# A change to a kernel

A Trainium2 kernel in raw Bass. Each change is traced through the code before it is run; then its result is given, and at the end why.

## The inputs

From the reference program:

~~~python
kernel_name = 'mk_gnn_resnorm_d2_gnn_r8_a479c0'
~~~

The reference program's inputs, by name, type and shape:

~~~text
x: float32 [1024, 768]
src: int32 [16384]
dst: int32 [16384]
L0_gnn_W1: float32 [768, 6144]
L0_gnn_a_src1: float32 [8, 768]
L0_gnn_a_dst1: float32 [8, 768]
L0_gnn_b1: float32 [6144]
L0_gnn_W2: float32 [6144, 768]
L0_gnn_a_src2: float32 [1, 768]
L0_gnn_a_dst2: float32 [1, 768]
L0_gnn_b2: float32 [768]
L1_gnn_W1: float32 [768, 768]
L1_gnn_b1: float32 [768]
L1_gnn_W2: float32 [768, 768]
L1_gnn_b2: float32 [768]
~~~

## The kernel

This version passes the check below. Parts that the changes do not touch are left out, as marked.

~~~python
import concourse.bass as bass
from concourse import mybir
from contextlib import ExitStack
F32 = mybir.dt.float32
F32R = mybir.dt.float32r
BF16 = mybir.dt.bfloat16
F16 = mybir.dt.float16
I16 = mybir.dt.int16
I32 = mybir.dt.int32
ALU = mybir.AluOpType
ACT = mybir.ActivationFunctionType
AX = mybir.AxisListType
P = 128
N = 1024
NB = N // P
# ... lines 16 to 18 left out
H = 8
E = 16384
ET = E // P
HALF = N // 2
# ... lines 23 to 32 left out
def split_products(nc, out, stationary, moving, first, last, grouped=True):
    (sh, sl), (mh, ml) = stationary, moving
    nc.tensor.matmul(out, sh, mh, start=first, stop=False, skip_group_check=not grouped)
    nc.tensor.matmul(out, sh, ml, start=False, stop=False, skip_group_check=not grouped)
    return nc.tensor.matmul(out, sl, mh, start=False, stop=last, skip_group_check=not grouped)
def gnn_resnorm(nc, x, src, dst, gat_w1, gat_a_src1, gat_a_dst1, gat_b1, gat_w2, gat_a_src2, gat_a_dst2, gat_b2,
                gcn_w1, gcn_b1, gcn_w2, gcn_b2, out):
    ctx = ExitStack()
    def sem(name):
        return nc.alloc_semaphore(name=name)
    with ctx:
        place = [SBUF_FROM]
        def sb(name, shape, dt, at=place):
            size = 2 if dt in (BF16, F16, I16) else 4
# ... lines 47 to 52 left out
        countT = sb("countT", [P, NB, N], I16)
# ... lines 54 to 66 left out
        banks = [psum[:, 512 * i:512 * (i + 1)] for i in range(8)]
# ... lines 68 to 75 left out
        def put(name, offset, shape, dt):
            size = 2 if dt in (BF16, F16, I16) else 4
            for n in shape[1:]:
                size *= n
            assert FREE + offset + size <= SBUF_TO, name
            return nc.alloc_sbuf_tensor_at(name, shape, dt, offset=FREE + offset)
        sxh = put("sxh", 0, [P, NB, D], F32R)
        sxl = put("sxl", 24576, [P, NB, D], F32R)
        cl = put("cl", 49152, [P, NB, HALF], F32R)
        ch = put("ch", 73792, [P, NB, HALF], F32R)
        x1 = put("x1", 139328, [P, NB, D], F32)
# ... lines 87 to 97 stand in the diff
    countT, ident, ones, ones_r = t["countT"], t["ident"], t["ones"], t["ones_r"]
    src_logit, src_logit02, dst_logit, bias1 = t["src_logit"], t["src_logit02"], t["dst_logit"], t["bias1"]
    dinv, gcn_bias1, many_i, a2_cols = t["dinv"], t["gcn_bias1"], t["many_i"], t["a2_cols"]
    logits_d, expo_d, dinv_d, mask_d, h2_d, h_d = (t[n] for n in ("logits_d", "expo_d", "dinv_d", "mask_d", "h2_d", "h_d"))
    x, gat_w1, gat_w2 = t["x"], t["gat_w1"], t["gat_w2"]
    logits2_d, x1_d = t["logits2_d"], t["x1_d"]
    x1, sxh, sxl, ch = t["x1"], t["sxh"], t["sxl"], t["ch"]
    xTh = put("xTh", 0, [P, FB, N], F32R)
# ... lines 106 to 114 left out
    a_bc = [put(f"a_bc{i}", 157696 + 4096 * i, [P, 2, CW], F32) for i in range(2)]
    staged = [put(f"staged{i}", 165888 + 2048 * i, [P, NB, P], BF16) for i in range(2)]
    lane_sums = put("lane_sums", 169984, [P, N], F32)
    ident_b = put("ident_b", 179200, [P, P], BF16)
    mask_late = put("mask_late", 174080, [P, 2, N], BF16)
    hot_key = [put("hot_key0", 86016, [P, SLOTS, NB * WD], BF16), put("hot_key1", 165888, [P, SLOTS, NB * WD], BF16)]
    hot_low = [put("hot_low0", 96256, [P, P, SLOTS], BF16), put("hot_low1", 176128, [P, P, SLOTS], BF16)]
    xr = put("xr", 102400, [P, NB, D], F32)
# ... lines 123 to 129 stand in the diff
    lane_i = put("lane_i", early + 9216, [P, NB * WD], I32)
    pair_i = put("pair_i", early + 11264, [NW, P], I32)
    win_i = put("win_i", early + 11776, [P, NW], I32)
    touchT = put("touchT", early + 12288, [NW, 2, P], F32)
    late = 184320
    key_f = put("key_f", late, [P, 2, P], F32)
    keyT = put("keyT", 182784, [P, 2 * P], F32)
# ... lines 137 to 144 stand in the diff
    range_i = put("range_i", late + 5376, [NW, 2], I32)
    small = 190464
    logit_parts = put("logit_parts", small, [P, NB, H, 2, 2], F32)
    logitT = put("logitT", small + 1024, [2 * NB, P], F32)
    dinvT = put("dinvT", small + 1536, [NB, P], F32)
    top = put("top", small + 2048, [P, HNB], F32)
    expo = put("expo", small + 2080, [P, 2, HNB], F32)
    deg = put("deg", small + 2176, [P, NB], F32)
# ... lines 153 to 196 left out
    moments = put("moments1", 100032, [P, NB, 2], F32)
    root = put("root1", 100096, [P, NB], F32)
    shift = put("shift1", 100128, [P, NB], F32)
    mask2 = put("mask2", 120832, [P, NB, N], BF16)
    a2_turned = [put("a2_turned0", 24576, [P, D], F32), put("a2_turned1", 12288, [P, D], F32)]
    turned = put("turned", 28672, [P, 2, HALF], F32)
    edges_in, rows_ready, const_g, const_v, const_c = (sem(n) for n in ("edges_in", "rows_ready", "const_g", "const_v", "const_c"))
    x_in = [sem(f"x_in{i}") for i in range(2)]
# ... lines 205 to 212 stand in the diff
    staged_done, staged_turned, deg_sum, mask_done = sem("staged_done"), sem("staged_turned"), sem("deg_sum"), sem("mask_done")
    mask_out = [sem(f"mask_out{i}") for i in range(2)]
    deg_step, root_done, dinv_done = sem("deg_step"), sem("root_done"), sem("dinv_done")
    dinvT_full, dinvT_done, dinv_out, many_full, many_done = (sem(n) for n in ("dinvT_full", "dinvT_done", "dinv_out", "many_full", "many_done"))
    w_in = [sem(f"w_in{i}") for i in range(2)]
    a_in = [sem(f"a_in{i}") for i in range(2)]
    w_hi, w0_lo, w_lo = sem("w_hi"), sem("w0_lo"), sem("w_lo")
    main_full, main_hi, main_lo, part_sum = sem("main_full"), sem("main_hi"), sem("main_lo"), sem("part_sum")
# ... lines 221 to 241 left out
    conv_sync, conv_gpsimd, conv_scalar, conv_vector, conv_tensor = graph_convolution(
        nc, put, banks, t, list(hot_ready + hot_free), agg_full, x1_normed, x1_out, sx_hi, sx_lo, bank_free, c_hi, c_loops)
# ... lines 244 to 250 left out
    def rest(c):
        return banks[3 * (c // 2) + 1][:, (c % 2) * REST:(c % 2 + 1) * REST]
    def row_parts(c):
        return ((0, 0, D),) if c % 2 == 0 else ((0, REST, CW), (CW, 0, REST))
    LOGITS2 = [(b, 0) for b in range(HNB)] + [(b, 1) for b in range(HNB)] + [(HNB, 0), (HNB + 1, 0), (HNB, 1), (HNB + 1, 1)] + \
              [(NB - 2, 0), (NB - 1, 0), (NB - 2, 1), (NB - 1, 1)]
    def logits2_by(b, k):
        return LOGITS2.index((b, k)) + 1
# ... lines 259 to 267 stand in the diff
    TURN_AT = {(4, 4): 0, (9, 2): 1, (10, 4): 2}
    TURNED_AT = {(4, 5): 0, (9, 3): 1, (10, 6): 2}
    SAVE_AT = {(4, 7): 0, (9, 5): 1, (11, 0): 2}
    SUMS_AT = [(5, 2), (5, 6), (6, 2), (6, 6)]
    DEG_PARTS = len(SUMS_AT)
    EXPONENTS_AT = [(7, 1), (8, 1), (10, 5)]
    def segments(q):
# ... lines 275 to 282 left out
            parts_before.append(parts_before[-1] + 2 * len(segments(q)))
    def mask_of(b):
        return mask[:, b, :] if b < HNB else mask_late[:, b % 2, :]
    def saved_steps(engine, g):
        q = ((g + 1) * P - 1) // CW
        for i in range(4):
            engine.wait_ge(h_saved[i], 16 * (2 * q + 2))
# ... lines 290 to 296 stand in the diff
            def load_weights(q):
                sp.dma_start(wr[q % 2][:, :, :], gat_w1[:, q * CW:(q + 1) * CW].rearrange("(f p) c -> p f c", p=P)).then_inc(w_in[q % 2], 16)
            def load_vectors(q):
                for k, name in enumerate(("gat_a_src1", "gat_a_dst1")):
                    sp.dma_start(a_bc[q % 2][:, k, :], t[name].rearrange("h c -> (h c)")[q * CW:(q + 1) * CW].partition_broadcast(P)).then_inc(a_in[q % 2], 16)
            def save_mask(b):
                sp.wait_ge(mask_done, 2 * b + 2)
# ... lines 304 to 330 left out
            sp.dma_start(edge_i[:, 0, :], t["src"].rearrange("(t p) -> t p", p=P)).then_inc(edges_in, 16)
            sp.dma_start(edge_i[:, 1, :], t["dst"].rearrange("(t p) -> t p", p=P)).then_inc(edges_in, 16)
# ... lines 333 to 339 left out
            for q in range(QN):
                for b in range(NB):
# ... lines 342 to 369 left out
                    if (q, b) == (5, 1):
                        sp.wait_ge(count_out, NW)
# ... lines 372 to 456 left out
            conv_sync(sp)
        @block.gpsimd
        def _(pool):
            nc.gpsimd.iota(lane_i[:, :], pattern=[[1, NB * WD]], base=0, channel_multiplier=0).then_inc(const_g, 1)
            nc.gpsimd.iota(pair_i[:, :], pattern=[[1, EP], [0, 2]], base=0, channel_multiplier=0).then_inc(const_g, 1)
            nc.gpsimd.iota(win_i[:, :], pattern=[[WD, NW]], base=0, channel_multiplier=0).then_inc(const_g, 1)
            nc.gpsimd.memset(ident[:, :], 0.0).then_inc(const_g, 1)
# ... lines 464 to 471 stand in the diff
                        pool.sem_clear(done)
                for b in (2 * (q - QM), 2 * (q - QM) + 1):
                    if 0 <= b < NB:
                        if b >= 2:
                            pool.wait_ge(staged_turned, b - 1)
                        nc.gpsimd.tensor_copy(staged[b % 2][:, :, :], countT[:, :, b * P:(b + 1) * P]).then_inc(staged_done, 1)
                i = (q + 1) % 2
                for f in range(FB):
                    pool.wait_ge(w_hi, FB * (q + 1) + f + 1)
                    nc.gpsimd.tensor_tensor(wl[i][:, f, :], wr[i][:, f, :], wh[i][:, f, :].bitcast(F32), ALU.subtract).then_inc(w_lo, 1)
# ... lines 482 to 491 left out
        def _(act):
            def weights_high(q, f):
                act.wait_ge(w_in[q % 2], 16 * (q // 2 + 1))
                nc.scalar.copy(wh[q % 2][:, f, :], wr[q % 2][:, f, :]).then_inc(w_hi, 1)
            def x_high(g):
                act.wait_ge(x_turned, g + 1)
                nc.scalar.copy(xTh[:, g % FB, (g // FB) * HALF:(g // FB + 1) * HALF], x_bank(g)[:, :]).then_inc(x_hi, 1)
# ... lines 499 to 503 left out
            nc.scalar.copy(key16[:, 0:P], banks[5][:, 0:P]).then_inc(key_out, 1)
            act.wait_ge(cols_full, 1)
            nc.scalar.copy(ident_b[:, :], ident[:, :]).then_inc(cols_done, 1)
            nc.scalar.copy(bias1[:, :], banks[4][:, 0:H * FB]).then_inc(cols_done, 1)
            nc.scalar.copy(a2_cols[:, :, :], banks[4][:, 256:256 + 2 * FB].rearrange("p (k c) -> p c k", k=2)).then_inc(cols_done, 1)
            nc.scalar.copy(gcn_bias1[:, :], banks[4][:, 256 + 2 * FB:256 + 3 * FB]).then_inc(cols_done, 1)
            for g in range(FB):
                if g == 0:
                    act.wait_ge(key_made, 2)
                x_high(g)
            for f in range(FB):
# ... lines 515 to 521 stand in the diff
                    act.wait_ge(h_saved[n % 4], 16 * (n // 4))
                nc.scalar.copy(st[n % 4][:, :, 0, :], banks[n % 6][:, :].rearrange("p (g c) -> p g c", g=4)).then_inc(main_hi, 1)
            def exponentials(v, i):
                if i == 0:
                    act.wait_ge(expo_in, 16 * (v + 1))
                if v * NB + i >= 2:
                    act.wait_ge(p_full, v * NB + i - 1)
                h = v % H
                nc.scalar.activation(e1[:, i % 2, :], expo_bc[:, 0, :], ACT.Exp, bias=src_logit[:, h, i:i + 1])
                nc.scalar.activation(e2[:, i % 2, :], expo_bc[:, 1, :], ACT.Exp, bias=src_logit02[:, h, i:i + 1]).then_inc(e_done, 1)
            def weight_high(v, i):
# ... lines 533 to 537 left out
                nc.scalar.copy(ph[v % 2][:, i, :], pf[:, i % 2, :]).then_inc(p_hi, 1)
            for q in range(QN):
                for b in range(NB):
# ... lines 541 to 551 left out
                    if q * NB + b in COUNT_AFTER:
                        count_leaves(COUNT_AFTER[q * NB + b])
# ... lines 554 to 571 left out
                    if (q, b) == (10, 2):
                        act.wait_ge(dinvT_full, 1)
                        nc.scalar.copy(dinvT[:, :], banks[7][0:NB, 0:P]).then_inc(dinvT_done, 1)
            weight_high(0, NB - 1)
            def second_high(g):
# ... lines 577 to 581 left out
                nc.scalar.copy(w2h[:, g % 3, :], w2r[:, g % 3, :]).then_inc(w2_hi, 1)
# ... lines 583 to 594 left out
            def leave_direct(c):
                nc.scalar.copy(rows[c // 2][:, c % 2, 0:CW], direct(c)[:, :]).then_inc(rows_out, 1)
            def leave_turned():
                for j in range(2):
                    for i in range(2):
                        nc.scalar.copy(rows[i][:, :, CW + j * P:CW + (j + 1) * P],
                                       banks[1 + 3 * j][:, 2 * i * P:(2 * i + 2) * P].rearrange("p (c n) -> p c n", c=2)).then_inc(rows_out, 1)
            def leave_rest(i):
                act.wait_ge(rows_turned, 1)
                nc.scalar.copy(rows[i][:, :, CW:D], banks[1 + 3 * i][:, :].rearrange("p (c f) -> p c f", c=2)).then_inc(rows_out, 1)
            def sum_high(v):
# ... lines 606 to 610 left out
                nc.scalar.copy(psum_h[:, :], psum_rows[:, :]).then_inc(sum_hi, 1)
            def early_high(b):
                act.wait_ge(h2_in[b // 2], 16)
                nc.scalar.copy(gh[0][:, b, 0:D], h2r[:, b, :]).then_inc(g_hi, 1)
# ... lines 615 to 692 left out
            def late_high(c):
                for to, at, n in row_parts(c):
                    last = nc.scalar.copy(gh[1][:, c, to:to + n], block_rows(c)[:, at:at + n])
# ... lines 696 to 708 left out
            for j in range(2):
                nc.scalar.copy(turned[:, j, :], banks[1 + 3 * j][:, :]).then_inc(rows_out, 1)
# ... lines 711 to 719 left out
            for c in (2, 3):
                for to, at, n in row_parts(c):
                    last = nc.scalar.copy(h2_late[:, c - 2, to:to + n], block_rows(c)[:, at:at + n])
                last.then_inc(late_out, 1)
            act.wait_ge(top2_sum, NB + HNB)
            nc.scalar.copy(logit_row[1][:, :], banks[6][:, :]).then_inc(row_out, 1)
            act.wait_ge(expo2_step, 7)
            for half in range(2):
                for i in range(NB + 1):
                    if i < NB:
                        if half == 1 and i == 0:
                            for k in range(2):
                                act.wait_ge(expo2_full, 3 + k)
                                nc.scalar.copy(expo_row[:, k, :], banks[7 - k][:, :]).then_inc(row_out, 1)
                            act.wait_ge(row_out, 3)
                        exponentials2(half, i)
                    if half == 1 and i == NB:
                        act.wait_ge(agg_full, HNB)
                        for j in range(NB):
                            counts_high(nc, ch, countT, 0, j).then_inc(c_hi, 1)
                    if i >= 1:
# ... lines 741 to 743 left out
                        nc.scalar.copy(p2h[half][:, i - 1, :], pfb[:, (i - 1) % 2, :]).then_inc(p_hi, 1)
# ... lines 745 to 753 left out
        def _(dve):
            nc.vector.memset(zero_b[:, :], 0.0).then_inc(hot_free[0], SLOTS)
            nc.vector.memset(ones[:, :], 1.0).then_inc(const_c, 1)
            dve.wait_ge(const_c, 1)
            nc.vector.tensor_copy(ones_r[:, :], ones[:, :]).then_inc(hot_free[1], SLOTS)
            nc.vector.memset(unlinked[:, :], -NOT_LINKED).then_inc(const_c, 1)
            nc.vector.memset(minus_one[:, :], -1.0).then_inc(const_c, 1)
            dve.wait_ge(const_g, 3)
            nc.vector.tensor_copy(lane[:, :], lane_i[:, :]).then_inc(const_v, 1)
            nc.vector.tensor_copy(upto[:, :], pair_i[:, :]).then_inc(const_v, 1)
            nc.vector.tensor_copy(win_f[:, :], win_i[:, :]).then_inc(const_v, 1)
            dve.wait_ge(const_v, 3)
            nc.vector.tensor_scalar(upto_end[:, :], upto[:, :], -1.0, float(EP), ALU.mult, ALU.add).then_inc(const_v, 1)
            dve.wait_ge(const_v, 4)
# ... lines 768 to 775 stand in the diff
            dve.wait_ge(key_int, 3)
            nc.vector.tensor_tensor(parts_i[:, 0, 0, :], parts_i[:, 0, 0, :], parts_i[:, 0, 1, :], ALU.add).then_inc(key_int, 1)
            dve.wait_ge(key_int, 5)
            nc.vector.tensor_tensor(key_f[:, 0, :], parts_i[:, 0, 0, :], parts_i[:, 1, 0, :], ALU.add).then_inc(key_made, 1)
            nc.vector.tensor_reduce(span[:, 0:1], edge_i[:, 1, :], AX.X, ALU.min).then_inc(span_done, 1)
            nc.vector.tensor_reduce(span[:, 1:2], edge_i[:, 1, :], AX.X, ALU.max).then_inc(span_done, 1)
            dve.wait_ge(span_done, 2)
            nc.vector.tensor_scalar(touch[:, 0, :], win_f[:, :], span[:, 0:1], float(-WD), ALU.subtract, ALU.is_gt).then_inc(span_done, 1)
            nc.vector.tensor_scalar(touch[:, 1, :], win_f[:, :], span[:, 1:2], None, ALU.is_le).then_inc(span_done, 1)
# ... lines 785 to 787 left out
            nc.vector.tensor_copy(keyT[:, 0:P], banks[6][:, 0:P]).then_inc(low_out, 1)
            dve.wait_ge(touch_full, 1)
            dve.wait_ge(const_v, 5)
            nc.vector.tensor_tensor(touchT[:, 0, :], banks[7][0:NW, 0:P], upto_end[0:NW, :], ALU.mult).then_inc(range_done, 1)
            nc.vector.tensor_tensor(touchT[:, 1, :], banks[7][0:NW, 0:P], upto[0:NW, :], ALU.mult).then_inc(range_done, 1)
# ... lines 793 to 796 left out
            nc.vector.tensor_scalar(range_f[:, 0:1], range_f[:, 0:1], FIRM / 2 + 1.0, -1.0, ALU.max, ALU.mult).then_inc(range_done, 1)
            dve.wait_ge(range_done, 5)
            nc.vector.tensor_scalar(range_f[:, 2:3], range_f[:, 0:1], float(EP), None, ALU.add).then_inc(range_done, 1)
            dve.wait_ge(range_done, 6)
            nc.vector.tensor_scalar(range_f[:, 3:4], range_f[:, 1:2], range_f[:, 2:3], FIRM / 2 + 1.0, ALU.subtract, ALU.max).then_inc(range_done, 1)
            dve.wait_ge(range_done, 7)
            nc.vector.tensor_scalar(range_f[:, 2:3], range_f[:, 2:3], 2.0, None, ALU.mult).then_inc(range_done, 1)
            dve.wait_ge(range_done, 8)
            nc.vector.tensor_copy(range_i[:, :], range_f[:, 2:4]).then_inc(range_done, 1)
            def x_low(g):
# ... lines 807 to 832 stand in the diff
                dve.wait_ge(w_hi, f + 1)
                nc.vector.tensor_tensor(wl[0][:, f, :], wr[0][:, f, :], wh[0][:, f, :].bitcast(F32), ALU.subtract).then_inc(w0_lo, 1)
            dve.wait_ge(range_done, 9)
            dve.wait_ge(low_out, 1)
            dve.wait_ge(key_out, 1)
            dve.wait_ge(lanes_made, 1)
            def logit_parts_of(q, b):
# ... lines 840 to 860 left out
            def logits_turned(m, bank):
# ... lines 862 to 864 left out
                nc.vector.tensor_copy(logitT[:, :], bank[0:2 * NB, 0:P]).then_inc(logitT_done, 1)
            def exponents(v, to):
# ... lines 867 to 872 left out
                for c in range(HNB):
                    if v * HNB + c:
                        dve.wait_ge(top_sum, v * HNB + c)
                    nc.vector.tensor_tensor_reduce(out=to, in0=row_bc[:, :], in1=mask[:, c, :], scale=1.0, scalar=LOWEST,
                                                   op0=ALU.subtract, op1=ALU.max, accum_out=top[:, c:c + 1]).then_inc(top_sum, 1)
# ... lines 878 to 886 left out
                nc.vector.tensor_tensor(expo[:, 0, :], ad, top[:, :], ALU.subtract).then_inc(expo_step, 1)
                nc.vector.scalar_tensor_tensor(out=expo[:, 1, :], in0=ad, scalar=SLOPE, in1=top[:, :], op0=ALU.mult, op1=ALU.subtract).then_inc(expo_step, 1)
            def weights(v, i):
# ... lines 890 to 897 left out
                nc.vector.scalar_tensor_tensor(out=pf[:, i % 2, :], in0=e1[:, i % 2, :], scalar=1.0,
                                               in1=countT[:, i, half * HALF:(half + 1) * HALF], op0=ALU.min, op1=ALU.mult).then_inc(p_full, 1)
            def weight_low(v, i):
                dve.wait_ge(p_hi, v * NB + i + 1)
                nc.vector.tensor_tensor(pl[v % 2][:, i, :], pf[:, i % 2, :], ph[v % 2][:, i, :].bitcast(F32), ALU.subtract).then_inc(p_lo, 1)
# ... lines 903 to 913 left out
            def sum_low(v):
                dve.wait_ge(sum_hi, v + 1)
                nc.vector.tensor_tensor(psum_l[:, :], psum_rows[:, :], psum_h[:, :].bitcast(F32), ALU.subtract).then_inc(sum_lo, 1)
            def second_low(g):
                dve.wait_ge(w2_hi, g + 1)
                nc.vector.tensor_tensor(w2l[:, g % 3, :], w2r[:, g % 3, :], w2h[:, g % 3, :].bitcast(F32), ALU.subtract).then_inc(w2_lo, 1)
            def inverse(v, bank):
# ... lines 921 to 923 left out
                nc.vector.reciprocal(rden[:, :], bank[:, :]).then_inc(rden_done, 1)
            for q in range(QN):
                for b in range(NB):
                    n = q * NB + b
                    logit_parts_of(q, b)
                    nc.vector.tensor_tensor(st[n % 4][:, :, 1, :], banks[n % 6][:, :].rearrange("p (g c) -> p g c", g=4),
                                            st[n % 4][:, :, 0, :].bitcast(F32), ALU.subtract).then_inc(main_lo, 1)
                    if q % 3 == 2 and b == NB - 1 and q < QN - 1:
                        logits_of(q // 3)
# ... lines 933 to 944 stand in the diff
                        dve.wait_ge(count_out, NW)
                        ts = slice(SUMS_AT.index((q, b)) * N // DEG_PARTS, (SUMS_AT.index((q, b)) + 1) * N // DEG_PARTS)
                        nc.vector.tensor_reduce(lane_sums[:, ts], countT[:, :, ts].rearrange("p s n -> p n s"), AX.X, ALU.add).then_inc(deg_sum, 1)
                    if (q, b) == (9, 5):
                        dve.wait_ge(deg_sum, DEG_PARTS + 1)
                        nc.vector.tensor_scalar(deg[:, :], banks[7][:, 0:NB], 1.0, None, ALU.add).then_inc(deg_step, 1)
                        dve.wait_ge(deg_step, 1)
# ... lines 952 to 989 left out
            def head_low(g):
                dve.wait_ge(h_hi, g + 1)
                nc.vector.scalar_tensor_tensor(out=hl[:, g % 3, :], in0=he[:, g % 2, :], scalar=1.0, in1=hh[:, g % 3, :].bitcast(F32),
                                               op0=ALU.subtract, op1=ALU.subtract).then_inc(h_lo, 1)
# ... lines 994 to 1021 left out
            def row_low(b):
# ... lines 1023 to 1032 left out
                for to, at, n in parts:
                    last = nc.vector.tensor_tensor(gl[b // HNB][:, b % HNB, to:to + n], row[:, at:at + n],
                                                   gh[b // HNB][:, b % HNB, to:to + n].bitcast(F32), ALU.subtract)
                last.then_inc(g_lo, 1)
            def top_of_early(b):
# ... lines 1038 to 1043 left out
                nc.vector.tensor_tensor_reduce(out=junk2[b % 2][:, 0:HALF], in0=logit_row[0][:, :], in1=mask2[:, b, 0:HALF], scale=1.0, scalar=LOWEST,
                                               op0=ALU.subtract, op1=ALU.max, accum_out=top_early[:, b:b + 1]).then_inc(top2_sum, 1)
            def top_of_all(b):
# ... lines 1047 to 1056 left out
                nc.vector.tensor_tensor_reduce(out=junk2[b % 2][:, 0:HALF], in0=row, in1=mask2[:, b, HALF:N], scale=1.0, scalar=LOWEST,
                                               op0=ALU.subtract, op1=ALU.max, accum_out=top2[:, b:b + 1]).then_inc(top2_sum, 1)
            def exponents2(half):
# ... lines 1060 to 1070 left out
                nc.vector.tensor_tensor(expo2[:, half, 0, :], ad, top2[:, bs], ALU.subtract).then_inc(expo2_step, 1)
                nc.vector.scalar_tensor_tensor(out=expo2[:, half, 1, :], in0=ad, scalar=SLOPE, in1=top2[:, bs], op0=ALU.mult, op1=ALU.subtract).then_inc(expo2_step, 1)
# ... lines 1073 to 1187 left out
            def weights2(half, i):
# ... lines 1189 to 1196 left out
                nc.vector.scalar_tensor_tensor(out=pfb[:, i % 2, :], in0=e1b[:, i % 2, :], scalar=1.0,
                                               in1=countT[:, i, half * HALF:(half + 1) * HALF], op0=ALU.min, op1=ALU.mult).then_inc(p_full, 1)
            def weight_low2(half, i):
                dve.wait_ge(p_hi, LATER + half * NB + i + 1)
                nc.vector.tensor_tensor(p2l[half][:, i, :], pfb[:, i % 2, :], p2h[half][:, i, :].bitcast(F32), ALU.subtract).then_inc(p_lo, 1)
            def bank_out(b):
# ... lines 1203 to 1209 left out
                for i, bank in enumerate((left, right)):
                    cs = slice(i * HC, (i + 1) * HC)
                    nc.vector.scalar_tensor_tensor(out=x1[:, b, cs], in0=bank[:, 0:HC], scalar=rden2[:, b:b + 1], in1=x1[:, b, cs],
# ... lines 1213 to 1228 left out
            def scaled_low(b):
                dve.wait_ge(sx_hi, b + 1)
                nc.vector.scalar_tensor_tensor(out=sxl[:, b, :], in0=x1[:, b, :], scalar=dinv[:, b:b + 1], in1=sxh[:, b, :].bitcast(F32),
                                               op0=ALU.mult, op1=ALU.subtract).then_inc(sx_lo, 1)
# ... lines 1233 to 1277 left out
            for c in range(HNB):
                loops_high(nc, ch, countT, ident, 0, c).then_inc(c_loops, 1)
# ... lines 1280 to 1289 left out
        def _(pe):
# ... lines 1291 to 1295 left out
            nc.tensor.transpose(banks[7][0:NW, 0:P], touch[:, 0, :], ident[:, :]).then_inc(touch_full, 1)
# ... lines 1297 to 1302 left out
            def turn_x(g):
# ... lines 1304 to 1313 left out
                if g >= FB + 4:
                    pe.wait_ge(x_lo, g - 3)
                for j in range(4):
                    last = nc.tensor.matmul(x_bank(g)[:, j * P:(j + 1) * P], xr[:, 4 * half + j, f * P:(f + 1) * P], ident[:, :],
                                            start=(j == 0), stop=(j == 3), is_transpose=True, skip_group_check=True)
                last.then_inc(x_turned, 1)
            def count(w, pairs):
# ... lines 1321 to 1337 stand in the diff
            pe.wait_ge(x_lo, FB)
            pe.wait_ge(w_hi, FB)
            for q in range(QN):
                if q >= 1:
                    pe.wait_ge(w_lo, FB * q)
                for b in range(NB):
                    n = q * NB + b
                    if n == 4:
# ... lines 1346 to 1353 left out
                        for f in range(FB):
                            pe.wait_ge(w0_lo, f + 1)
                            last = nc.tensor.matmul(banks[0][:, :], xTh[:, f, bs], wl[0][:, f, :], start=False, stop=(f == FB - 1))
                    for f in range(FB) if n else ():
                        last = split_products(nc, banks[n % 6][:, :], (xTh[:, f, bs], xTl[:, f, bs]), (wh[q % 2][:, f, :], wl[q % 2][:, f, :]),
                                              f == 0, f == FB - 1)
                    last.then_inc(main_full, 1)
                    if n in X_AFTER:
                        for g in X_AFTER[n]:
                            turn_x(g)
                    if n + 1 in COUNT_AFTER:
                        w = COUNT_AFTER[n + 1]
                        pairs = pe.value_load(range_i[w:w + 1, 1:2], min_val=FIRM // 2 + 1, max_val=EP)
                    if n in COUNT_AFTER:
                        count(COUNT_AFTER[n], pairs)
                    if (q, b) in BLOCK_AT:
                        m = BLOCK_AT[(q, b)]
                        pe.wait_ge(staged_done, m + 1)
                        if m == 0:
                            pe.wait_ge(logitT_done, 1)
                        else:
                            pe.wait_ge(mask_done, 2 * m)
                        for s in range(NB):
                            last = nc.tensor.matmul(banks[6 + s // 4][:, (s % 4) * P:(s % 4 + 1) * P], staged[m % 2][:, s, :], ident_b[:, :],
                                                    start=True, stop=True)
# ... lines 1379 to 1385 left out
                    if (q, b) in TURN_AT:
                        m = TURN_AT[(q, b)]
                        pe.wait_ge(logit_sum, 3 * m + 3)
                        if m == 0:
                            pe.wait_ge(count_out, NW)
# ... lines 1391 to 1416 left out
            def project_turned(u, k):
# ... lines 1418 to 1420 left out
                first, final = u % H == 0 and k == 0, u % H == H - 1 and k == FB - 1
                if first and u:
                    pe.wait_ge(rows_out, 10)
                for j in range(2):
                    fs = slice(CW + j * P, CW + (j + 1) * P)
                    last = split_products(nc, banks[1 + 3 * j][:, :], (w2h[:, g % 3, fs], w2l[:, g % 3, fs]), (hh[:, g % 3, :], hl[:, g % 3, :]),
                                          first, final, grouped=False)
                if final:
                    last.then_inc(turn_full, 1)
            def project_direct(u, k, blocks):
                g = u * FB + k
                first, final = u % H == 0 and k == 0, u % H == H - 1 and k == FB - 1
                for c in blocks:
                    bs = slice(c * P, (c + 1) * P)
                    last = split_products(nc, direct(c)[:, :], (hh[:, g % 3, bs], hl[:, g % 3, bs]), (w2h[:, g % 3, 0:CW], w2l[:, g % 3, 0:CW]),
                                          first, final, grouped=False)
# ... lines 1437 to 1448 left out
            def sum_weights(v, bank):
                pe.wait_ge(sum_lo, v + 1)
                nc.tensor.matmul(bank[:, :], ones_r[:, :], psum_h[:, :], start=True, stop=False)
                nc.tensor.matmul(bank[:, :], ones_r[:, :], psum_l[:, :], start=False, stop=True).then_inc(den_full, 1)
# ... lines 1453 to 1495 left out
            def spread(bank, c, column):
                return nc.tensor.transpose(bank[:, c * P:(c + 1) * P], column.to_broadcast([P, P]), ident[:, :])
            def keep_clock(bank, n):
                for i in range(n):
                    nc.tensor.matmul(bank[:, :], gh[0][:, 0, 0:P], gh[0][:, 0, 0:HALF], start=True, stop=True, skip_group_check=True)
# ... lines 1501 to 1513 left out
            many_linked = pe.value_load(many_i[0:1, 0:1], min_val=0, max_val=N * NB)
# ... lines 1515 to 1557 left out
def normalise(nc, dve, row, stats, moments, root, n, added, step, root_done):
# ... lines 1559 to 1568 left out
    nc.vector.tensor_scalar(row, row, moments[:, 0:1], root, ALU.subtract, ALU.mult).then_inc(step, 1)
def counts_high(nc, high, countT, half, i):
    return nc.scalar.copy(high[:, i, :], countT[:, i, half * HALF:(half + 1) * HALF])
def loops_high(nc, high, countT, ident, half, c):
    i = half * HNB + c
    return nc.vector.tensor_tensor(high[:, i, c * P:(c + 1) * P], countT[:, i, i * P:(i + 1) * P], ident[:, :], ALU.add)
def counts_low(nc, dve, low, high, countT, ident, half, number, step, done):
    for i in range(NB):
        c = i - half * HNB
        loops = 0 <= c < HNB
        nc.vector.tensor_tensor(low[:, i, :], countT[:, i, half * HALF:(half + 1) * HALF], high[:, i, :].bitcast(F32),
                                ALU.subtract).then_inc(step if loops else done, 1)
# ... lines 1581 to 1584 left out
def graph_convolution(nc, put, banks, t, spare, x1_agg, x1_normed, x1_out, sx_hi, sx_lo, bank_free, ch_hi, ch_loops):
    countT, ident, dinv, gcn_bias1 = t["countT"], t["ident"], t["dinv"], t["gcn_bias1"]
# ... lines 1587 to 1658 left out
    def gpsimd(pool):
# ... lines 1660 to 1662 left out
        for i in range(NB):
            count = rows[:, i % HNB, 0:HALF]
            if i >= HNB:
                pool.wait_ge(c0_lo, i - HNB + 1)
            nc.gpsimd.tensor_copy(count, countT[:, i, 0:HALF]).then_inc(c0_step, 1)
            pool.wait_ge(c0_step, 2 * i + 1 if i < HNB else HNB + i + 1)
            low = nc.gpsimd.tensor_tensor(cl[:, i, :], count, ch[:, i, :].bitcast(F32), ALU.subtract)
# ... lines 1670 to 1680 left out
    def scalar(act):
        def chunk_high(g):
# ... lines 1683 to 1688 left out
            nc.scalar.copy(wh[:, g % PARTS, :], wr[:, g % RAW, :]).then_inc(w_hi, 1)
        for half in range(2):
            for f in range(FB):
# ... lines 1692 to 1694 left out
                nc.scalar.copy(yh[:, f, :], yf[:, f % 2, :]).then_inc(y_hi, 1)
# ... lines 1696 to 1704 left out
            if half == 0:
                act.wait_ge(c0_lo, NB)
                for i in range(NB):
                    counts_high(nc, ch, countT, 1, i).then_inc(c_hi, 1)
            for s in range(FB + PARTS, CH):
                chunk_high(half * CH + s)
            if half == 1:
                act.wait_ge(row_done[0], HNB)
                act.wait_ge(row_done[1], HNB)
                for b in range(HNB):
                    nc.scalar.copy(xh[:, b, :], rows[:, b, :]).then_inc(rows_hi, 1)
# ... lines 1716 to 1723 left out
        for i in range(NB):
            counts_high(nc, ch2, countT, 0, i).then_inc(c_hi, 1)
# ... lines 1726 to 1729 left out
    def vector(dve):
        def chunk_low(g):
# ... lines 1732 to 1734 left out
            nc.vector.tensor_tensor(wl[:, g % PARTS, :], wr[:, g % RAW, :], wh[:, g % PARTS, :].bitcast(F32), ALU.subtract).then_inc(w_lo, 1)
        for half in range(2):
            hs = slice(half * HALF, (half + 1) * HALF)
            for f in range(FB + 1):
# ... lines 1739 to 1748 left out
                if f >= 1:
                    dve.wait_ge(y_hi, half * FB + f)
                    nc.vector.tensor_tensor(yl[:, f - 1, :], yf[:, (f - 1) % 2, :], yh[:, f - 1, :].bitcast(F32), ALU.subtract).then_inc(y_lo, 1)
# ... lines 1752 to 1754 left out
            for k in range(FB):
                dve.wait_ge(h_out, half * FB + k + 1)
                nc.vector.tensor_tensor(hl[:, k, :], hf[:, k % 2, :], hh[:, k, :].bitcast(F32), ALU.subtract).then_inc(h_lo, 1)
                if k + PARTS < CH:
                    chunk_low(half * CH + k + PARTS)
            if half == 0:
                dve.wait_ge(c_hi, NB)
                for c in range(HNB):
                    loops_high(nc, ch, countT, ident, 1, c).then_inc(c_loops, 1)
                dve.wait_ge(c_loops, HNB)
                dve.wait_ge(c0_lo, NB)
                counts_low(nc, dve, cl, ch, countT, ident, 1, 0, c_step, c_lo)
            for s in range(FB + PARTS, CH):
                chunk_low(half * CH + s)
            if half == 1:
                for b in range(HNB):
                    dve.wait_ge(rows_hi, b + 1)
                    nc.vector.tensor_tensor(xl[:, b, :], rows[:, b, :], xh[:, b, :].bitcast(F32), ALU.subtract).then_inc(rows_lo, 1)
            for c in range(HNB):
# ... lines 1774 to 1776 left out
                else:
                    for i in range(2):
                        cs = slice(i * HC, (i + 1) * HC)
                        dve.wait_ge(rows_hi, HNB + 2 * c + i + 1)
                        nc.vector.scalar_tensor_tensor(out=xl[:, HNB + c, cs], in0=banks[2 * c + i][:, 0:HC], scalar=dinv[:, HNB + c:HNB + c + 1],
                                                       in1=xh[:, HNB + c, cs].bitcast(F32), op0=ALU.mult, op1=ALU.subtract).then_inc(rows_lo, 1)
        dve.wait_ge(c_hi, 2 * NB)
        for c in range(HNB):
            loops_high(nc, ch2, countT, ident, 0, c).then_inc(c_loops, 1)
        dve.wait_ge(c_loops, 2 * HNB)
        counts_low(nc, dve, cl2, ch2, countT, ident, 0, 1, c_step, c_lo)
# ... lines 1788 to 1813 left out
        for i in range(2):
            cs = slice(i * HC, (i + 1) * HC)
            nc.vector.tensor_scalar(x1[:, b, cs], x1[:, b, cs], moments[:, b, 0:1], root[:, b:b + 1], ALU.subtract, ALU.mult).then_inc(norm_step, 1)
    def tensor(pe, many):
        pe.wait_ge(ch_hi, NB)
        pe.wait_ge(ch_loops, HNB)
        for group in ((0, 1, 2, 3), (4, 5)):
            for b in range(NB):
# ... lines 1822 to 1824 left out
                for f in group:
# ... lines 1826 to 1828 left out
                    nc.tensor.matmul(banks[f][:, :], xh[:, b, fs], ch[:, b, :], start=(b == 0), stop=False, skip_group_check=True)
                    if b < NB - 1:
                        nc.tensor.matmul(banks[f][:, :], xl[:, b, fs], ch[:, b, :], start=False, stop=False, skip_group_check=True)
            with pe.If(many > 0):
                pe.wait_ge(c0_lo, NB)
                for f in group:
                    for b in range(NB):
                        nc.tensor.matmul(banks[f][:, :], xh[:, b, f * P:(f + 1) * P], cl[:, b, :], start=False, stop=False, skip_group_check=True)
            for f in group:
                nc.tensor.matmul(banks[f][:, :], xl[:, NB - 1, f * P:(f + 1) * P], ch[:, NB - 1, :], start=False, stop=True,
                                 skip_group_check=True).then_inc(y_full, 1)
        for half in range(2):
# ... lines 1841 to 1843 left out
            for f in range(FB) if half else ():
                bank = banks[f % 2]
# ... lines 1846 to 1850 left out
                for b in range(NB):
                    nc.tensor.matmul(bank[:, :], xh[:, b, fs], ch[:, b, :], start=(b == 0), stop=False)
                with pe.If(many > 0):
                    pe.wait_ge(c_lo, NB)
                    for b in range(NB):
                        nc.tensor.matmul(bank[:, :], xh[:, b, fs], cl[:, b, :], start=False, stop=False)
                for b in range(NB):
                    last = nc.tensor.matmul(bank[:, :], xl[:, b, fs], ch[:, b, :], start=False, stop=(b == NB - 1))
# ... lines 1859 to 1894 left out
        for n in range(NB):
# ... lines 1896 to 1906 left out
            for i, bank in enumerate(pair):
                cs = slice(i * HC, (i + 1) * HC)
                for s in range(NB):
                    if n == 0:
                        pe.wait_ge(rows_hi, s + 1 if s < HNB else HNB + 2 * (s - HNB) + 2)
                    nc.tensor.matmul(bank[:, 0:HC], high[:, s, bs], xh[:, s, cs], start=(s == 0), stop=False)
                with pe.If(many > 0):
                    pe.wait_ge(c_lo, NB * (1 + n // HNB))
                    for s in range(NB):
                        nc.tensor.matmul(bank[:, 0:HC], low[:, s, bs], xh[:, s, cs], start=False, stop=False)
                for s in range(NB):
                    if n == 0:
                        pe.wait_ge(rows_lo, s + 1 if s < HNB else HNB + 2 * (s - HNB) + 2)
                    last = nc.tensor.matmul(bank[:, 0:HC], high[:, s, bs], xl[:, s, cs], start=False, stop=(s == NB - 1))
# ... lines 1921 to 1941 left out
~~~

## The check

Each version is built for the chip and then run in the instruction-level simulator with its race detector on. The run must end, and the outputs must be finite and agree with the reference within bounds. A version can fail by a data race, a semaphore race, a deadlock, NaN or inf, wrong values, a read of memory that it has not written, or a refusal by the build. The simulator fills memory that was never written with NaN and refuses most reads of bytes that still belong to an earlier tile.

## Change 1, to the kernel above

~~~diff
--- before.py
+++ after.py
@@ -87,11 +87,11 @@
         graph_and_layers(nc, sem, put, psum, banks, locals())
 CW = 512
 QN = H * D // CW
-WD = 64
+WD = 32
 NW = N // WD
-TG = 8
-FIRM = 8
+FIRM = 4
 SLOTS = FIRM + 2
+HOT_SEMS = 16
 EP = ET // 2
 U = 2 * H
 def graph_and_layers(nc, sem, put, psum, banks, t):
@@ -123,7 +123,7 @@
     early = 24576
     edge_i = put("edge_i", early, [P, 2, P], I32)
     parts_i = put("parts_i", early + 1024, [P, 2, 2, P], I32)
-    lanes = put("lanes", 180224, [P, P, TG], I16)
+    lanes = put("lanes", 180224, [P, P, FIRM], I16)
     key16 = put("key16", 182272, [P, 2 * P], I16)
     rows_in = put("rows_in", early + 7168, [H * FB, P], F32)
     small_in = put("small_in", early + 7680, [FB, 3, P], F32)
@@ -137,8 +137,8 @@
     upto = put("upto", late + 2048, [NW, P], F32)
     upto_end = put("upto_end", late + 2560, [NW, P], F32)
     touch = put("touch", late + 3072, [P, 2, NW], F32)
-    win_f = put("win_f", late + 3200, [P, NW], F32)
-    lane = put("lane", late + 3264, [P, NB * WD], F16)
+    win_f = put("win_f", late + 3328, [P, NW], F32)
+    lane = put("lane", late + 3456, [P, NB * WD], F16)
     zero_b = put("zero_b", late + 4288, [P, 512], BF16)
     span = put("span", late + 5312, [P, 2], F32)
     range_f = put("range_f", late + 5344, [NW, 4], F32)
@@ -205,8 +205,9 @@
     key_int, key_made, keyT_full, low_out, key_out = (sem(n) for n in ("key_int", "key_made", "keyT_full", "low_out", "key_out"))
     span_done, touch_full, range_done = sem("span_done"), sem("touch_full"), sem("range_done")
     low_hot, lanes_made = sem("low_hot"), sem("lanes_made")
-    hot_ready = [sem(f"hot_ready{w}") for w in range(NW)]
-    hot_free = [sem(f"hot_free{w}") for w in range(NW)]
+    hot_ready = [sem(f"hot_ready{w}") for w in range(HOT_SEMS)]
+    hot_free = [sem(f"hot_free{w}") for w in range(HOT_SEMS)]
+    hot_cleared = sem("hot_cleared")
     count_full, count_out = sem("count_full"), sem("count_out")
     cols_full, cols_done = sem("cols_full"), sem("cols_done")
     x_turned, x_hi, x_lo = sem("x_turned"), sem("x_hi"), sem("x_lo")
@@ -259,9 +260,8 @@
     STEPS = QN * NB
     XG = 2 * FB
     X_AFTER = {0: range(FB, FB + 4), 1: range(FB + 4, XG)}
-    HOT_A = {2 * w + 1: w for w in range(NW)}
-    HOT_B = {2 * w + 2: w for w in range(NW)}
-    COUNT_AFTER = {2 * w + 4: w for w in range(NW)}
+    HOT_AT = {w + 1: w for w in range(NW)}
+    COUNT_AFTER = {w + 3: w for w in range(NW)}
     QM = 5
     BLOCK_AT = {(QM + b // 2, 1 + 4 * (b % 2)): b for b in range(NB)}
     MASK_AT = {(QM + b // 2, 3 + 4 * (b % 2)): b for b in range(NB)}
@@ -290,7 +290,7 @@
     def x_bank(g):
         return banks[g if g < FB else (6, 7, 4, 5, 6, 7)[g - FB]]
     def count_bank(w):
-        return banks[6 + w % 2]
+        return banks[6 + w % 2][:, 0:NB * WD]
     with nc.Block() as block:
         @block.sync
         def _(sp):
@@ -464,8 +464,13 @@
             pool.wait_ge(const_g, 4)
             nc.gpsimd.affine_select(out=ident[:, :], in_=ident[:, :], compare_op=ALU.not_equal, fill=1.0, base=0,
                                     pattern=[[-1, P]], channel_multiplier=1).then_inc(const_g, 1)
-            nc.gpsimd.iota(lanes[:, :, :], pattern=[[1, P], [0, TG]], base=0, channel_multiplier=0).then_inc(lanes_made, 1)
+            nc.gpsimd.iota(lanes[:, :, :], pattern=[[1, P], [0, FIRM]], base=0, channel_multiplier=0).then_inc(lanes_made, 1)
             for q in range(QN - 1):
+                if q in (2, 3):
+                    pool.wait_ge(count_out, 8 * (q - 1))
+                    for w in range(8 * (q - 2), 8 * (q - 1)):
+                        pool.sem_clear(hot_ready[w % HOT_SEMS]).then_inc(hot_cleared, 1)
+                        pool.sem_clear(hot_free[w % HOT_SEMS]).then_inc(hot_cleared, 1)
                 if q == QM:
                     pool.wait_ge(count_out, NW)
                     for done in hot_ready + hot_free:
@@ -515,7 +520,7 @@
                 weights_high(0, f)
             def count_leaves(w):
                 act.wait_ge(count_full, w + 1)
-                nc.scalar.copy(countT[:, :, w * WD:(w + 1) * WD], count_bank(w)[:, :].rearrange("p (s d) -> p s d", s=NB)).then_inc(count_out, 1)
+                nc.scalar.copy(countT[:, :, w * WD:(w + 1) * WD], count_bank(w).rearrange("p (s d) -> p s d", s=NB)).then_inc(count_out, 1)
             def main_high(n):
                 act.wait_ge(main_full, n + 1)
                 if n >= 4:
@@ -768,8 +773,8 @@
             nc.vector.tensor_scalar(upto[:, :], upto[:, :], 1.0, None, ALU.add).then_inc(const_v, 1)
             dve.wait_ge(edges_in, 32)
             nc.vector.tensor_scalar(parts_i[:, 1, 1, :], edge_i[:, 0, :], P - 1, None, ALU.bitwise_and).then_inc(key_int, 1)
-            nc.vector.tensor_scalar(parts_i[:, 0, 0, :], edge_i[:, 1, :], 6, 9, ALU.logical_shift_right, ALU.logical_shift_left).then_inc(key_int, 1)
-            nc.vector.tensor_scalar(parts_i[:, 0, 1, :], edge_i[:, 0, :], 7, 6, ALU.logical_shift_right, ALU.logical_shift_left).then_inc(key_int, 1)
+            nc.vector.tensor_scalar(parts_i[:, 0, 0, :], edge_i[:, 1, :], 5, 8, ALU.logical_shift_right, ALU.logical_shift_left).then_inc(key_int, 1)
+            nc.vector.tensor_scalar(parts_i[:, 0, 1, :], edge_i[:, 0, :], 7, 5, ALU.logical_shift_right, ALU.logical_shift_left).then_inc(key_int, 1)
             nc.vector.tensor_scalar(parts_i[:, 1, 0, :], edge_i[:, 1, :], WD - 1, None, ALU.bitwise_and).then_inc(key_int, 1)
             dve.wait_ge(key_int, 1)
             nc.vector.tensor_copy(key_f[:, 1, :], parts_i[:, 1, 1, :]).then_inc(key_made, 1)
@@ -807,26 +812,25 @@
                 dve.wait_ge(x_hi, g + 1)
                 ns = slice((g // FB) * HALF, (g // FB + 1) * HALF)
                 nc.vector.tensor_tensor(xTl[:, g % FB, ns], x_bank(g)[:, :], xTh[:, g % FB, ns].bitcast(F32), ALU.subtract).then_inc(x_lo, 1)
-            def hot_some(w, first, js):
-                for j in js:
-                    nc.vector.tensor_scalar(hot_key[w % 2][:, j, :], lane[:, :], keyT[:, bass.ds(first + j, 1)], float(-NB * WD * w),
-                                            ALU.subtract, ALU.is_equal).then_inc(hot_ready[w], 1)
-            def hot_begin(w, first):
+            def hot(w):
+                first = dve.value_load(range_i[w:w + 1, 0:1], min_val=0, max_val=ET - SLOTS)
+                pairs = dve.value_load(range_i[w:w + 1, 1:2], min_val=FIRM // 2 + 1, max_val=EP)
+                if w >= HOT_SEMS and w % 8 == 0:
+                    dve.wait_ge(hot_cleared, HOT_SEMS * (w // 8 - 1))
                 if w >= 2:
                     dve.wait_ge(count_full, w - 1)
                 nc.vector.tensor_tensor(hot_low[w % 2][:, :, 0:FIRM], lanes[:, :, :],
-                                        key16[:, bass.ds(first, FIRM)].unsqueeze(1).to_broadcast([P, P, FIRM]), ALU.is_equal).then_inc(hot_ready[w], 1)
-                hot_some(w, first, range(FIRM // 2))
-            def hot_end(w, first):
-                hot_some(w, first, range(FIRM // 2, FIRM))
-                pairs = dve.value_load(range_i[w:w + 1, 1:2], min_val=FIRM // 2 + 1, max_val=EP)
+                                        key16[:, bass.ds(first, FIRM)].unsqueeze(1).to_broadcast([P, P, FIRM]), ALU.is_equal).then_inc(hot_ready[w % HOT_SEMS], 1)
+                for j in range(FIRM):
+                    nc.vector.tensor_scalar(hot_key[w % 2][:, j, :], lane[:, :], keyT[:, bass.ds(first + j, 1)], float(-NB * WD * w),
+                                            ALU.subtract, ALU.is_equal).then_inc(hot_ready[w % HOT_SEMS], 1)
                 with dve.Fori(FIRM // 2, pairs) as q:
-                    dve.wait_ge(hot_free[w], q * 2 + 2)
+                    dve.wait_ge(hot_free[w % HOT_SEMS], q * 2 + 2)
                     nc.vector.tensor_tensor(hot_low[w % 2][:, :, FIRM:SLOTS], lanes[:, :, 0:2],
-                                            key16[:, bass.ds(q * 2 + first, 2)].unsqueeze(1).to_broadcast([P, P, 2]), ALU.is_equal).then_inc(hot_ready[w], 1)
+                                            key16[:, bass.ds(q * 2 + first, 2)].unsqueeze(1).to_broadcast([P, P, 2]), ALU.is_equal).then_inc(hot_ready[w % HOT_SEMS], 1)
                     for j in range(2):
                         nc.vector.tensor_scalar(hot_key[w % 2][:, FIRM + j, :], lane[:, :], keyT[:, bass.ds(q * 2 + first + j, 1)], float(-NB * WD * w),
-                                                ALU.subtract, ALU.is_equal).then_inc(hot_ready[w], 1)
+                                                ALU.subtract, ALU.is_equal).then_inc(hot_ready[w % HOT_SEMS], 1)
             for g in range(FB):
                 x_low(g)
             for f in range(FB):
@@ -933,12 +937,8 @@
                     if q == 0 and b in X_AFTER:
                         for g in X_AFTER[b]:
                             x_low(g)
-                    if n in HOT_B:
-                        hot_end(HOT_B[n], first)
-                    if n in HOT_A:
-                        w = HOT_A[n]
-                        first = dve.value_load(range_i[w:w + 1, 0:1], min_val=0, max_val=ET - SLOTS)
-                        hot_begin(w, first)
+                    if n in HOT_AT:
+                        hot(HOT_AT[n])
                     if (q, b) in TURNED_AT:
                         logits_turned(TURNED_AT[(q, b)], banks[6])
                     if (q, b) in SUMS_AT:
@@ -1321,17 +1321,19 @@
                 bank = count_bank(w)
                 if w >= 2:
                     pe.wait_ge(count_out, w - 1)
+                if w + 1 >= HOT_SEMS and (w + 1) % 8 == 0 and w + 1 < NW:
+                    pe.wait_ge(hot_cleared, HOT_SEMS * ((w + 1) // 8 - 1))
                 for j in range(FIRM):
-                    pe.wait_ge(hot_ready[w], j + 2)
-                    mm = nc.tensor.matmul(bank[:, :], hot_low[w % 2][:, :, j], hot_key[w % 2][:, j, :],
+                    pe.wait_ge(hot_ready[w % HOT_SEMS], j + 2)
+                    mm = nc.tensor.matmul(bank, hot_low[w % 2][:, :, j], hot_key[w % 2][:, j, :],
                                           start=(j == 0), stop=False, skip_group_check=True)
                     if j == 0 and 2 <= w + 1 < NW:
-                        mm.then_inc(hot_free[w + 1], SLOTS)
+                        mm.then_inc(hot_free[(w + 1) % HOT_SEMS], SLOTS)
                 with pe.Fori(FIRM // 2, pairs) as q:
                     for j in range(2):
-                        pe.wait_ge(hot_ready[w], q * 3 + (j - 1))
-                        nc.tensor.matmul(bank[:, :], hot_low[w % 2][:, :, FIRM + j], hot_key[w % 2][:, FIRM + j, :],
-                                         start=False, stop=False, skip_group_check=True).then_inc(hot_free[w], 1)
+                        pe.wait_ge(hot_ready[w % HOT_SEMS], q * 3 + (j + 1))
+                        nc.tensor.matmul(bank, hot_low[w % 2][:, :, FIRM + j], hot_key[w % 2][:, FIRM + j, :],
+                                         start=False, stop=False, skip_group_check=True).then_inc(hot_free[w % HOT_SEMS], 1)
                 nc.tensor.matmul(bank[:, 0:P], zero_b[:, 0:P], zero_b[:, 0:P], start=False, stop=True, skip_group_check=True).then_inc(count_full, 1)
             for g in range(FB):
                 turn_x(g)
~~~

### Trace

1. Hunks in order.
- Constants: `WD` 64→32, so `NW` 16→32; `FIRM` 8→4; `SLOTS` 10→6; `TG` goes; `HOT_SEMS = 16`.
- `lanes` becomes [P, P, 4] I16.
- `win_f` and `lane` move to late+3328 and late+3456.
- `hot_ready` and `hot_free` hold 16 semaphores each; `hot_cleared` is new.
- `HOT_AT = {w+1: w}` and `COUNT_AFTER = {w+3: w}` replace the two-step schedules.
- `count_bank` becomes 256 columns of bank 6 or 7.
- Pool clears the semaphores of eight windows at q = 2 and q = 3.
- `count_leaves` drops a slice.
- Key shifts become 5/8 and 7/5.
- `hot(w)` merges begin and end and takes semaphores modulo 16.
- The vector main loop calls `hot` once a step.
- `count` gets a wait on `hot_cleared`, modulo indices and a new loop threshold.

2. Space. `touch` is 2·32·4 = 256 bytes, late+3072..3328. `win_f` is 128 bytes, to 3456. `lane` is 256·2 = 512 bytes, to 3968, below `zero_b` at 4288. `lanes` is 1024 bytes, 180224..181248, below `key16` at 182272. `lane_i` is 1024 bytes, early+9216..10240. `win_i` is 128 bytes, ending at early+11904. `hot_key` (3072) and `hot_low` (1536) shrink. Nothing new overlaps.

3. Keys. The key is (dst>>5)·256 + (src>>7)·32 + (dst & 31), at most 31·256+255 = 8191, exact in fp32. Lane values 0..255 are exact in F16. Window w starts at 256w, matching `float(-NB * WD * w)`. The bank's 256 columns rearrange to s=8, d=32 and leave into `countT[:, :, 32w:32w+32]`. The arithmetic holds.

4. `hot_ready` by hand. The firm part gives 1+4 = 5; PE waits `j + 2` = 2..5. First loop trip, q=2: low 6, keys 7 and 8; PE waits `q * 3 + (j + 1)` = 7, 8. q=3: 9, 10, 11; PE waits 10, 11. This matches.

5. `hot_free` by hand. q=2 waits for 6 = `SLOTS`, given by window w-1's first matmul, or by the two initial increments for windows 0 and 1. q=3 waits for 8, that is 6 plus two loop matmuls of window w. The counts match when DVE and PE run the same number of trips.

6. Does clearing race with use? At q=2 Pool waits `count_out` 8, so windows 0..7 have left; PE's last `hot_ready` waits and `hot_free` increments precede `count_full`, and DVE's last `hot_free` wait precedes the last `hot_ready` increment. Sixteen clears bring `hot_cleared` to 16. DVE at w=16 waits 16, at w=24 waits 32. PE waits 16 in window 15 before raising `hot_free[0]`, and 32 in window 23 before raising `hot_free[8]`. Closed by `pe.wait_ge(hot_cleared, ...)` ahead of the j loop.

7. Can Pool arrive too late? Pool's q=1 trip ends with `w_lo` at 12, which PE needs before n=16. `hot(16)` comes at n=17, and `count_out` 8 comes at n=10. Likewise `w_lo` 18 before n=24, `hot(24)` at n=25, `count_out` 16 at n=18. No cycle appears here.

8. Does `count(0)`, now at n=3, overwrite bank 6 while x group 10 is still read? `x_low(10)` and `x_low(11)` come at DVE step 1 before `hot(0)`, and each waits `x_hi`. PE waits `hot_ready[0] >= 2`. The Trainium skill's page on the tensor engine gives VectorE a strict FIFO queue, and the PSUM page says engine-attached updates fire on completion. The read is over before the write.

9. Engine distance. DVE in `hot(w)` at step w+1 needs PE's window w loop at step w+3 for its second trip. PE step w+3 reuses the bank of step w-3, already drained by DVE, and `count(w)` waits `count_out` w-1, from ACT step w+1. The two-step lead is enough. The last window is counted at n=34 = (4,2), before the (4,4) wait for `count_out` NW.

10. Which `pairs` does PE use? The unchanged PE lines are `if n + 1 in COUNT_AFTER:` ... `pairs = pe.value_load(range_i[w:w + 1, 1:2], ...)`, followed by `if n in COUNT_AFTER:` `count(COUNT_AFTER[n], pairs)`. Under the old map only even n were keys, so load and count fell on different steps. Now the keys are 3..34, every step. At n=2 window 0's value is loaded. At n=3, n+1=4 is a key, so window 1's value replaces it, and then `count(0, pairs)` runs with window 1's bound. At n=20, `count(17)` has window 18's bound. At n=33, `count(30)` has window 31's; at n=34 nothing is loaded and `count(31)` has its own.

11. DVE's `hot(w)` loads its own row: `range_i[w:w + 1, 1:2]`. So DVE runs pairs(w)-2 trips and PE pairs(w+1)-2. Suppose pairs(w)=3 and pairs(w+1)=4: PE runs q=3 and waits for `hot_ready` 10 while DVE stopped at 8. `count_full` never rises for w, and ACT waits for it: hang. Suppose pairs(w)=4 and pairs(w+1)=3: DVE at q=3 waits for `hot_free` 8; PE does run q=2 and gives it, so DVE finishes, but PE skips two slots and edges are dropped, giving wrong counts. DVE hangs if it is two or more trips longer.

12. Do neighbouring windows differ? The input body is left out. A firm part of 4 tiles out of 128 for 32 windows fits dst sorted, at about 512 edges or 4 tiles per window. A window starting slightly before tile 4w and ending slightly past tile 4w+4 spans 4 pairs; most others span 3, the clamp. With random degrees such a crossing is likely among 32 windows. If dst were unsorted, all windows would have 64 pairs and the mismatch would be harmless; likewise if all clamp to 3.

13. Weighing. Slots, clears and space close. The stale-by-one bound is certain in the code, and its effect depends on data. The rise 3→4 comes before the fall 4→3 in window order, unless window 0 is the long one, so the hang at the window before it is met first. The forecast is a deadlock, with a pass left for equal bounds.

Verdict before the run: it deadlocks (chance of passing: 17 in 100).

### Result

The version deadlocked.

~~~text
DeadlockException: Deadlock detected!
simulate(): machine quiescent with 12 timeline(s) still parked — deadlock:
  Core 0: PE waits for ACT, ACT waits for PE.
  The program has branches, so an instruction said to be still to come may never run.
  Core 0: PE is stuck at I-11870 (Matmult, kernel.py:1335): hot_ready9 (Sem126) is 8 and must be >= 10. ACT I-4369 (TensorCopy, kernel.py:1717) would add 1, but comes 1600 instructions after I-1912, where ACT is stuck; 19 more instructions would add to it.
  Core 0: ACT is stuck at I-1912 (TensorCopy, kernel.py:523): count_full (Sem150) is 9 and must be >= 10. PE I-11877 (Matmult, kernel.py:1337) would add 1, but comes 5 instructions after I-11870, where PE is stuck; 22 more instructions would add to it.
  Core 0: DVE is stuck at I-20933 (FusedRegOps, just before kernel.py:829): hot_free10 (Sem143)
~~~

## Trying a fix

Steps 10 and 11 found this fault. PE at line 1335 needs `hot_ready9` at 10, a fourth pair, but DVE stopped at 8. ACT's 9 of 10 on `count_full` follows. DVE's line is cut at `hot_free10`. Each count must precede the next load.

~~~diff
--- before.py
+++ after.py
@@ -1364,9 +1364,9 @@
                         for g in X_AFTER[n]:
                             turn_x(g)
+                    if n in COUNT_AFTER:
+                        count(COUNT_AFTER[n], pairs)
                     if n + 1 in COUNT_AFTER:
                         w = COUNT_AFTER[n + 1]
                         pairs = pe.value_load(range_i[w:w + 1, 1:2], min_val=FIRM // 2 + 1, max_val=EP)
-                    if n in COUNT_AFTER:
-                        count(COUNT_AFTER[n], pairs)
                     if (q, b) in BLOCK_AT:
                         m = BLOCK_AT[(q, b)]
~~~

Window 0's bound is loaded at n = 2 and used at n = 3 before window 1's is loaded, and so on to window 31, so PE and DVE run equal trips. No semaphore, count or byte is added. The failed run stopped near window 9, so the clears and the reuse from window 16 on have not been exercised; by hand their counts and orders close. What remains is a fault there or in a left-out line that still assumes 16 windows. Chance of passing: 84 in 100.

The patched version passed the check.

The run confirms that count-then-load cures the fault and that reuse of the semaphores from window 16 on holds in the simulator; the patched version was not run on a chip. In the failed run the clears and the reuse from window 16 on were certainly not reached. No wait, semaphore or slot is added, so the whole change stays. What it gives up is the load's place ahead of the count on the same step. No other printed place needs the same mend: `hot(w)` loads both of its values from its own row.

## Why change 1 failed

The deciding rule comes from the code: both sides of a handshake loop must run equal trips, so a bound loaded one step ahead must be used before the next load replaces it. The map `2 * w + 4` protected these lines before, since the load for one window and the count of another could not share a step.

A chip would be harmed too. The debugging page of the Trainium skill lists unsatisfiable semaphore waits as a cause of hangs.

The trace in hindsight. Step 10 decided it by placing load and count on one step, and step 11 turned unequal bounds into the very wait that PE was stuck on. Step 12 rested on left-out lines: that dst is sorted and that neighbouring bounds differ was a guess. The failing run settles it for one pair: window 9's bound is 3 and window 10's is at least 4. It also supports step 13's order, a rise met before any fatal fall. The silent loss of edges where the bound falls by one trip is not shown by that run, which stopped before its outputs could be compared; the patched version does not have it, since each window now gets its own bound. Its pass also bears out steps 4 to 9 in the simulator: slots, clears and the lead of DVE over PE.

To carry over. When a schedule map is made denser, check each value loaded one step ahead against its use on that same step: a load that now precedes the use in program order replaces the value, and the two engines of a handshake loop may run unequal trips.
